# A change to a kernel

A Trainium2 kernel in raw Bass. Each change is traced through the code before it is run; then its result is given, and at the end why.

## The inputs

From the reference program:

~~~python
kernel_name = 'mk_decoder_preln_d1_seqx_r4_27b6a4'
~~~

The reference program's inputs, by name, type and shape:

~~~text
x: float32 [64, 128, 256]
ctx_1024: float32 [64, 128, 256]
fside_Bx1xSxS2_0: float32 [64, 1, 128, 128]
L0_attn_Wq: float32 [256, 256]
L0_attn_bq: float32 [256]
L0_attn_Wk: float32 [256, 256]
L0_attn_bk: float32 [256]
L0_attn_Wv: float32 [256, 256]
L0_attn_bv: float32 [256]
L0_attn_Wo: float32 [256, 256]
L0_attn_bo: float32 [256]
L0_xattn_Wq: float32 [1024, 256]
L0_xattn_Wk: float32 [1024, 256]
L0_xattn_Wv: float32 [1024, 256]
L0_xattn_Wo: float32 [256, 1024]
L0_ffn_w1: float32 [1024, 256]
L0_ffn_b1: float32 [1024]
L0_ffn_w2: float32 [256, 1024]
L0_ffn_b2: float32 [256]
~~~

## The kernel

This version passes the check below. Parts that the changes do not touch are left out, as marked.

~~~python
from contextlib import ExitStack
import concourse.bass as bass
from concourse import mybir
F32 = mybir.dt.float32
F32R = mybir.dt.float32r
F16 = mybir.dt.float16
BF16 = mybir.dt.bfloat16
ALU = mybir.AluOpType
ACT = mybir.ActivationFunctionType
AX = mybir.AxisListType.X
RMAX = bass.bass_isa.ReduceOp.max
P = 128
D = 256
DT = D // P
# ... lines 15 to 17 left out
DH = 64
# ... lines 19 to 22 left out
QUAD = 4
QUADS = 2 * HEADS // QUAD
VW = DH + 2
# ... lines 26 to 29 left out
QP = 127.0
MIN_RANGE = 1e-6
# ... lines 32 to 43 stand in the diff
    eng.wait_ge(sem, value)
def split_products(pe, out, lhs, rhs, last=True, first=True):
    pe.matmul(out, lhs[HI], rhs[HI], start=first, stop=False)
    pe.matmul(out, lhs[HI], rhs[LO], start=False, stop=False)
    return pe.matmul(out, lhs[LO], rhs[HI], start=False, stop=last)
def prepare_weights(nc, dram, keep, psum):
    with ExitStack() as ctx:
        def sb(name, shape, dt=F32):
            return ctx.enter_context(nc.sbuf_tensor(name, shape, dt))
        def sem(name):
            return ctx.enter_context(nc.semaphore(name))
# ... lines 55 to 84 left out
        def _(sp):
            for n in ("Wq", "Wk", "Wv", "Wo"):
                sp.dma_start(attn_w[n][:], dram["attn_" + n].rearrange("(t p) e -> p t e", p=P)).then_inc(attn_loaded, 16)
            for n in ("Wq", "Wk", "Wv"):
                sp.dma_start(cross[n][:], dram["xattn_" + n].rearrange("(t p) d -> p t d", p=P)).then_inc(cross_loaded, 16)
            sp.dma_start(cross_o[:], dram["xattn_Wo"].rearrange("(t p) e -> p t e", p=P)).then_inc(cross_loaded, 16)
            sp.wait_ge(bias_loaded, 16 * 6)
        @block.gpsimd
        def _(pool):
            pool.memset(keep["ident"][:], 0.0).then_inc(ident_zero, 1)
# ... lines 95 to 127 left out
        def _(pe):
            ident = keep["ident"]
            def begin(n):
                if n >= 4:
                    pe.wait_ge(job_done, n - 3)
                return bank_of(n)
# ... lines 134 to 197 left out
        def _(dve):
# ... lines 199 to 231 left out
            def quantise(k, w):
# ... lines 233 to 236 left out
                dve.reciprocal(winv[:, k:k + 1], keep["w_scale"][:, k:k + 1]).then_inc(scale_step, 1)
                dve.wait_ge(scale_step, 2 * k + 2)
                dve.tensor_scalar(w[:], w[:], winv[:, k:k + 1], MAGIC, ALU.mult, ALU.add).then_inc(quant_step, 1)
# ... lines 240 to 261 left out
def attentions(nc, dram, keep, psum, x2_dram):
    with ExitStack() as ctx:
        def sb(name, shape, dt=F32):
            return ctx.enter_context(nc.sbuf_tensor(name, shape, dt))
        def sem(name):
            return ctx.enter_context(nc.semaphore(name))
        x_in = sb("x_in", [P, 2, D])
        ctx_in = sb("ctx_in", [P, 2, D])
        x_bias = sb("x_bias", [P, 2, D])
# ... lines 271 to 274 left out
        v_fold = sb("v_fold", [P, 2, 2, D], F32R)
# ... lines 276 to 291 left out
        probs = sb("probs", [P, 2, P])
# ... lines 293 to 296 left out
        xn1_t = sb("xn1_t", [P, 2, DT, 2 * P], F32R)
        row_rq = sb("row_rq", [P, 2])
# ... lines 299 to 301 left out
        rstd = sb("rstd", [P, 2])
        stats1 = sb("stats1", [P, 2, 6])
# ... lines 304 to 310 stand in the diff
        k_stack = sb("k_stack", [P, 2, 2, ET, 2 * P], F16)
        v_nat = sb("v_nat", [P, 2, 2, HEADS, VW], F16)
        mask = sb("mask", [P, 2, P])
        scores = sb("scores", [P, 2, QUAD, P])
        score_max = sb("score_max", [P, 2, QUAD])
        neg_max = sb("neg_max", [P, 2, QUAD])
# ... lines 317 to 323 stand in the diff
        sc_bank = lambda q: psum[:, 2 + q % 2, :]
        et_bank = lambda q: psum[:, 4 + q % 2, :]
# ... lines 326 to 332 stand in the diff
        et_full, et_hi, et_free = sem("et_full"), sem("et_hi"), sem("et_free")
        bj_full, bj_hi, bj_free = sem("bj_full"), sem("bj_hi"), sem("bj_free")
        stats_x, moments_x, eps_x, rstd_x, xn_ready = (sem(n) for n in ("stats_x", "moments_x", "eps_x", "rstd_x", "xn_ready"))
        stats_x1, moments_x1, eps_x1, rstd_x1, xn1_ready = (sem(n) for n in ("stats_x1", "moments_x1", "eps_x1", "rstd_x1", "xn1_ready"))
# ... lines 337 to 341 left out
        scores_ready, exp_ready, den_ready = sem("scores_ready"), sem("exp_ready"), sem("den_ready")
        fj = lambda i, k: i * FJ + (k + 1)
        fj_his = lambda i, k: i * len(WITH_HI) + (WITH_HI.index(k) + 1)
        bj = lambda j, name: j * BJ + (BACK.index(name) + 1)
        bj_his = lambda j, c: j * 4 + (c + 1)
        quad = lambda j, q: j * QUADS + (q + 1)
        hilo = lambda t, *at: (t[(slice(None), HI, *at)], t[(slice(None), LO, *at)])
        tok = lambda b: slice(b * P, (b + 1) * P)
        tile = lambda t: slice(t * P, (t + 1) * P)
        block = ctx.enter_context(nc.Block())
        @block.sync
        def _(sp):
            x_pairs = dram["x"].rearrange("(i b) s d -> i s b d", b=2)
# ... lines 355 to 362 stand in the diff
                    sp.dma_start(x_in[:], x_pairs[i + 1]).then_inc(x_loaded, 16)
# ... lines 364 to 374 stand in the diff
                        wait_apart(sp, sc_full, quad(j, 7))
                    for part in (HI, LO):
                        for parity in range(2):
# ... lines 378 to 392 stand in the diff
            sp.dma_start(ctx_in[:], ctx_pairs[0]).then_inc(ctx_loaded, 16)
            for b in range(2):
                sp.dma_start(mask[:, b, :], mask_rows[0, b]).then_inc(mask_loaded[b], 16)
            body(0, True, False, True)
            with sp.Fori(1, PAIRS - 1) as i:
# ... lines 398 to 400 left out
            for b in range(2):
                wait_apart(sp, x2_free[b], 16 * (PAIRS + 1))
        @block.gpsimd
        def _(pool):
            def reciprocal_deviation(i, moments_done, mom, ve, eps_done, out, done):
                wait_apart(pool, moments_done, i + 1)
                pool.tensor_scalar(ve[:], mom[:, :, 1], EPS, None, ALU.add).then_inc(eps_done, 1)
                pool.wait_ge(eps_done, i + 1)
                pool.tensor_tensor(out[:], ve[:], keep["half"], ALU.pow).then_inc(done, 1)
            def body(i, front, back):
                if front:
                    reciprocal_deviation(i, moments_x, moments, var_eps, eps_x, rstd, rstd_x)
                if back:
                    if not front:
                        pool.wait_ge(bj_free, bj(i - 2, "out1") + FREE)
                    wait_apart(pool, fj_free, fj(i - 1, J_AO) + FREE)
# ... lines 417 to 428 left out
        def _(pe):
            ident = keep["ident"][:]
# ... lines 431 to 440 stand in the diff
                    bank = begin(k)
# ... lines 442 to 455 stand in the diff
                def x_transpose():
                    pe.wait_ge(xn_ready, i + 1)
                    transpose_pair(J_X, xn)
                def fold_query():
# ... lines 460 to 470 stand in the diff
                    for b in range(2):
# ... lines 472 to 508 stand in the diff
                    for h in range(QUAD):
                        t, parity = t0 + h // 2, h % 2
                        for part in (HI, LO):
                            mm = pe.matmul(bank[:, tile(h)], q_stack[:, parity, t, tok(b)],
                                           k_stack[:, part, parity, t, tok(b)], start=(part == HI), stop=(part == LO))
                    mm.then_inc(sc_full, 1)
                def exp_transpose(q):
                    pe.wait_ge(exp_ready, quad(j, q))
                    pe.wait_ge(et_free, quad(j, q))
                    for h in range(QUAD):
                        mm = pe.transpose(et_bank(q)[:, tile(h)], expd[:, q % 2, h, :], ident)
                    mm.then_inc(et_full, 1)
                def back_begin(name):
                    k = BACK.index(name)
                    pe.wait_ge(bj_free, bj(j, name))
                    return bj_bank(k)
                def weigh(q):
                    b = q // QUAD
                    pe.wait_ge(et_free, quad(j, q) + FREE)
                    pe.wait_ge(fj_free, fj(j, (J_VV1, J_VV3)[b]) + FREE)
                    bank = back_begin(f"pv{q}")
                    for h in range(QUAD):
                        head = QUAD * (q % QUAD) + h
                        mm = split_products(pe, bank[:, h * VW:(h + 1) * VW], hilo(exp_t[:, q % 2], h),
                                            hilo(v_nat, b, head))
                    mm.then_inc(bj_full, 1)
                def heads_transpose(c):
# ... lines 536 to 542 stand in the diff
                    bank = back_begin(f"out{b}")
                    for kt in range(ET):
# ... lines 545 to 620 stand in the diff
            with pe.Fori(1, PAIRS) as i:
                body(i, True, True)
            body(PAIRS, False, True)
        def landing(k):
            bank = fj_bank(k)
            pair = bank.rearrange("p (t s) -> p t s", t=2)
            if k == J_CTX:
                return ctx_t, (), pair
            if k == J_X:
                return xn_t, (), pair
# ... lines 631 to 644 stand in the diff
        @block.scalar
        def _(act):
            def body(i, front, back):
                j = i - 1
                def hi(k):
# ... lines 650 to 657 stand in the diff
                                                ACT.Identity, bias=keep["g_bias"][:, t:t + 1])
# ... lines 659 to 665 stand in the diff
                        op = act.activation(expd[:, q % 2, h, :], scores[:, q % 2, h, :], ACT.Exp,
                                            bias=neg_max[:, q % 2, h:h + 1])
                    op.then_inc(exp_ready, 1)
                def exp_hi(q):
                    act.wait_ge(et_full, quad(j, q))
                    act.activation(exp_t[:, q % 2, HI], et_bank(q).rearrange("p (h s) -> p h s", h=QUAD),
                                   ACT.Copy).then_inc(et_hi, 1)
                def heads_hi(c):
                    act.wait_ge(bj_full, bj(j, f"ct{c}"))
                    act.activation(heads_t[:, HI, 4 * (c % 2):4 * (c % 2) + 4, :],
                                   bj_bank(BACK.index(f"ct{c}")).rearrange("p (t s) -> p t s", t=4),
                                   ACT.Copy).then_inc(bj_hi, 1)
                def self_softmax():
                    act.wait_ge(softmax_in, i + 1)
                    for b in range(2):
                        for k, (src, dst, scale) in enumerate(((win_in, win_e, 1.0), (sparse_in, sparse_e, 1.0),
                                                               (comp_in, comp_e, 1.0 / GROUP))):
# ... lines 683 to 745 stand in the diff
            body(PAIRS, False, True)
        @block.vector
        def _(dve):
            dve.memset(v_nat[:, HI, :, :, DH:DH + 1], 1.0)
            dve.memset(v_nat[:, HI, :, :, DH + 1:VW], 0.0)
            dve.memset(v_nat[:, LO, :, :, DH:VW], 0.0)
            dve.memset(start[:, 0:1], 0.0).then_inc(fj_free, FREE)
            dve.memset(start[:, 1:2], 0.0).then_inc(sc_free, FREE)
            dve.memset(start[:, 2:3], 0.0).then_inc(et_free, FREE)
# ... lines 755 to 760 stand in the diff
                    dve.wait_ge(fj_hi, fj_his(i, k))
                    if k == J_G:
                        for t in range(DT):
                            op = dve.scalar_tensor_tensor(g_t[:, LO, t, :], fj_bank(k)[:, t * 2 * P:(t + 1) * 2 * P],
                                                          keep["g_bias"][:, t:t + 1], g_t[:, HI, t, :].bitcast(F32),
                                                          ALU.add, ALU.subtract)
                    else:
                        dst, at, src = landing(k)
# ... lines 769 to 778 stand in the diff
                    op.then_inc(stats_done, 1)
# ... lines 780 to 783 left out
                def normalise(src, mom, rs, rstd_done, dst, done):
# ... lines 785 to 788 left out
                    op.then_inc(done, 1)
                def add_mask(q):
                    b = q // QUAD
                    if q % QUAD == 0:
                        wait_apart(dve, mask_loaded[b], 16 * (j + 1))
                    wait_apart(dve, sc_full, quad(j, q))
                    for h in range(QUAD):
                        op = dve.tensor_tensor_reduce(scores[:, q % 2, h, :], sc_bank(q)[:, tile(h)], mask[:, b, :],
                                                      1.0, NEG, ALU.add, ALU.max, score_max[:, q % 2, h:h + 1])
                    op.then_inc(sc_free, 1)
                def negate_max(q):
                    dve.wait_ge(sc_free, quad(j, q) + FREE)
                    dve.tensor_scalar(neg_max[:, q % 2, :], score_max[:, q % 2, :], -1.0, None,
                                      ALU.mult).then_inc(scores_ready, 1)
# ... lines 803 to 825 stand in the diff
                    dve.tensor_tensor(heads_t[:, LO, at, :], bj_bank(BACK.index(f"ct{c}")).rearrange("p (t s) -> p t s", t=4),
                                      heads_t[:, HI, at, :].bitcast(F32), ALU.subtract).then_inc(bj_free, 1)
                def raw_scores():
                    dve.wait_ge(rq_ready, i * 2 + 2)
                    dve.wait_ge(fj_full, fj(i, J_RAW))
                    for b in range(2):
# ... lines 832 to 838 stand in the diff
                            wait_apart(dve, fj_free, fj(i, J_RAW) + FREE)
                        else:
                            wait_apart(dve, top_out, i * 16 + (2 * (r - 1) + b + 1))
                        dve.max(top8[:, b, :], (raw if r == 0 else left)[:, b, :]).then_inc(top_found, 1)
                    for b in range(2):
                        wait_apart(dve, top_found, i * 16 + (2 * r + b + 1))
                        dve.match_replace(left[:, b, :], top8[:, b, :], (raw if r == 0 else left)[:, b, :],
                                          NEG).then_inc(top_out, 1)
                def window_and_compressed():
                    wait_apart(dve, fj_free, fj(i, J_RAW) + FREE)
                    for b in range(2):
                        dve.tensor_tensor_reduce(win_in[:, b, :], raw[:, b, :], keep["causal"][:], 1.0, NEG,
                                                 ALU.add, ALU.max, maxes[:, b, 0:1])
                    dve.tensor_reduce(comp_in[:], raw[:].rearrange("p b (g f) -> p b g f", f=GROUP), AX,
                                      ALU.add).then_inc(comp_ready, 1)
                    dve.wait_ge(comp_ready, i + 1)
                    dve.tensor_reduce(maxes[:, :, 2], comp_in[:], AX, ALU.max)
                def sparse():
                    dve.wait_ge(top_out, i * 16 + 16)
                    dve.scalar_tensor_tensor(sparse_in[:], left[:], NEG, raw[:], ALU.is_equal,
                                             ALU.mult).then_inc(sparse_ready, 1)
                    dve.wait_ge(sparse_ready, i + 1)
                    dve.tensor_reduce(maxes[:, :, 1], sparse_in[:], AX, ALU.max).then_inc(max_ready, 1)
                    dve.wait_ge(max_ready, i + 1)
                    dve.tensor_tensor(neg_maxes[:], maxes[:], keep["negs"][:], ALU.mult).then_inc(softmax_in, 1)
                def mix():
                    dve.wait_ge(softmax_exp, i + 1)
                    dve.reciprocal(inv_sums[:], sums[:]).then_inc(inv_ready, 1)
                    dve.wait_ge(inv_ready, i + 1)
                    dve.tensor_tensor(weights[:], inv_sums[:], keep["third"][:], ALU.mult).then_inc(weights_ready, 1)
                    dve.wait_ge(weights_ready, i + 1)
                    for b in range(2):
                        dve.tensor_scalar(mix_a[:, b, :], win_e[:, b, :], weights[:, b, 0:1], None,
                                          ALU.mult).then_inc(mix_a_ready, 1)
                    for b in range(2):
                        dve.wait_ge(mix_a_ready, i * 2 + (b + 1))
                        dve.scalar_tensor_tensor(mix_b[:, b, :], sparse_e[:, b, :], weights[:, b, 1:2], mix_a[:, b, :],
                                                 ALU.mult, ALU.add).then_inc(mix_b_ready, 1)
                    for b in range(2):
                        dve.wait_ge(mix_b_ready, i * 2 + (b + 1))
                        dve.scalar_tensor_tensor(probs[:, b, :].rearrange("p (g f) -> p g f", f=GROUP),
                                                 comp_e[:, b, :].unsqueeze(2).to_broadcast([P, P // GROUP, GROUP]),
                                                 weights[:, b, 2:3], mix_b[:, b, :].rearrange("p (g f) -> p g f", f=GROUP),
                                                 ALU.mult, ALU.add).then_inc(probs_ready, 1)
                def first_residual():
                    dve.wait_ge(x_bias_ready, i + 1)
                    if back:
# ... lines 886 to 892 stand in the diff
                    dve.wait_ge(x2_free[b], 16 * (j + 1))
                    if b == 1:
                        dve.wait_ge(x1_kept, j + 1)
                    dve.tensor_tensor(x2[:, b, :], bj_bank(BACK.index(f"out{b}"))[:, 0:D],
                                      x1[:, 0, :] if b == 0 else x1_old[:], ALU.add).then_inc(bj_free, 1)
# ... lines 898 to 980 stand in the diff
            with dve.Fori(1, PAIRS) as i:
                body(i, True, True)
            body(PAIRS, False, True)
def feed_forward(nc, keep, psum, x2_dram, out_dram):
    with ExitStack() as ctx:
        def sb(name, shape, dt=F32):
            return ctx.enter_context(nc.sbuf_tensor(name, shape, dt))
        def sem(name):
            return ctx.enter_context(nc.semaphore(name))
# ... lines 990 to 1035 left out
        def _(sp):
            def load(g):
                sp.dma_start(x_load[:], x2_groups[g]).then_inc(loaded, 16)
            load(0)
            with sp.Fori(1, GROUPS) as g:
                wait_apart(sp, norm_done, g)
                load(g)
            def reload(n, side):
                sp.dma_start(x_again[:, side], x2_groups[n]).then_inc(again_loaded[side], 16)
            reload(0, 0)
            reload(1, 1)
            def store(n):
                wait_apart(sp, acc_free, GB * (n + 2))
# ... lines 1049 to 1143 left out
            dve.tensor_copy(ident16[:], keep["ident"][:]).then_inc(ident_done, 1)
# ... lines 1145 to 1225 left out
def decoder_layer(nc, dram, out_dram):
    with ExitStack() as ctx:
        def sb(name, shape, dt=F32):
            return ctx.enter_context(nc.sbuf_tensor(name, shape, dt))
        x2_dram = nc.dram_tensor("x2_residual", (NB, P, D), F32, kind="Internal").ap()
        psum = ctx.enter_context(nc.psum_tensor("banks", [P, 8, 512], F32))
        keep = {
            "ident": sb("ident", [P, P]),
            "w1_q": sb("w1_q", [P, DT, INNER], BF16),
            "w2_q": sb("w2_q", [P, ET, D], BF16),
            "w_scale": sb("w_scale", [P, 2]),
            "b1_col": sb("b1_col", [P, ET]),
# ... lines 1238 to 1241 left out
        with ExitStack() as inner:
            def weight(name, shape, dt=F32):
                keep[name] = inner.enter_context(nc.sbuf_tensor(name, shape, dt))
# ... lines 1245 to 1277 left out
~~~

## The check

Each version is built for the chip and then run in the instruction-level simulator with its race detector on. The run must end, and the outputs must be finite and agree with the reference within bounds. A version can fail by a data race, a semaphore race, a deadlock, NaN or inf, wrong values, a read of memory that it has not written, or a refusal by the build. The simulator fills memory that was never written with NaN and refuses most reads of bytes that still belong to an earlier tile.

## Change 1, to the kernel above

~~~diff
--- before.py
+++ after.py
@@ -32,12 +32,21 @@
 MAGIC = 12582912.0
 HI, LO = 0, 1
 FREE = 2
-(J_CTX, J_X, J_G, J_V0, J_V1, J_RAW, J_K0, J_K1, J_K2, J_K3, J_VV0, J_PT0, J_PT1, J_VV1, J_AO,
- J_X1, J_VV2, J_VV3, J_Q0, J_Q1, J_Q2, J_Q3) = range(22)
+(J_X1, J_CTX, J_Q0, J_X, J_Q1, J_G, J_V0, J_Q2, J_V1, J_RAW, J_Q3, J_K0, J_K1, J_K2, J_K3, J_VV0, J_VV1,
+ J_PT0, J_PT1, J_VV2, J_AO, J_VV3) = range(22)
 FJ = 22
+J_Q = (J_Q0, J_Q1, J_Q2, J_Q3)
+J_VV = (J_VV0, J_VV1, J_VV2, J_VV3)
+OF_LAST_PAIR = (J_X1, *J_Q)
 WITH_HI = [k for k in range(FJ) if k not in (J_RAW, J_AO)]
-BACK = ["pv0", "pv1", "ct0", "pv2", "pv3", "ct1", "out0", "pv4", "pv5", "ct2", "pv6", "pv7", "ct3", "out1"]
+BACK = ["pv0", "pv1", "pv2", "ct0", "pv3", "ct1", "pv4", "pv5", "out0", "pv6", "ct2", "pv7", "ct3", "out1"]
 BJ = len(BACK)
+def steps(k, jobs, front, back):
+    has = lambda m: back if m in OF_LAST_PAIR else front
+    at, n = jobs.index(k), 1
+    while at - n >= 0 and not has(jobs[at - n]):
+        n += 1
+    return n
 def wait_apart(eng, sem, value):
     value = value if isinstance(value, int) else eng.to_reg(value)
     eng.wait_ge(sem, 1)
@@ -304,7 +313,7 @@
         moments1 = sb("moments1", [P, 2, 2])
         var_eps1 = sb("var_eps1", [P, 2])
         rstd1 = sb("rstd1", [P, 2])
-        start = sb("start", [P, 6])
+        start = sb("start", [P, 10])
         q_t = sb("q_t", [P, 2, ET, 2 * P], F16)
         k_t = sb("k_t", [P, 2, ET, 2 * P], F16)
         q_stack = sb("q_stack", [P, 2, ET, 2 * P], F16)
@@ -317,7 +326,7 @@
         expd = sb("expd", [P, 2, QUAD, P])
         exp_t = sb("exp_t", [P, 2, 2, QUAD, P], F16)
         inv_den = sb("inv_den", [P, 2, QUAD])
-        heads_out = sb("heads_out", [P, 2 * QUAD * DH])
+        heads_out = sb("heads_out", [P, 2, 2 * QUAD * DH])
         heads_t = sb("heads_t", [P, 2, ET, P], F32R)
         x2 = sb("x2", [P, 2, D])
         fj_bank = lambda k: psum[:, k % 2, :]
@@ -326,7 +335,8 @@
         bj_bank = lambda k: psum[:, 6 + k % 2, :]
         x_loaded, ctx_loaded = sem("x_loaded"), sem("ctx_loaded")
         mask_loaded = [sem("mask_loaded0"), sem("mask_loaded1")]
-        q_stacked, k_stacked = sem("q_stacked"), sem("k_stacked")
+        q_stacked = [sem(f"q_stacked{n}") for n in range(4)]
+        k_stacked = sem("k_stacked")
         x2_free = [sem("x2_free0"), sem("x2_free1")]
         fj_full, fj_hi, fj_free = sem("fj_full"), sem("fj_hi"), sem("fj_free")
         sc_full, sc_free = sem("sc_full"), sem("sc_free")
@@ -355,8 +365,16 @@
             ctx_pairs = dram["ctx"].rearrange("(i b) s d -> i s b d", b=2)
             mask_rows = dram["mask"].rearrange("(i b) one s k -> i b (one s) k", b=2)
             x2_rows = x2_dram.rearrange("(i b) s d -> i b s d", b=2)
+            def stack_queries(i, n):
+                wait_apart(sp, fj_free, fj(i, J_Q[n]) + FREE)
+                for part in (HI, LO):
+                    for parity in range(2):
+                        sp.dma_start(q_stack[64 * part:64 * part + 64, parity, 2 * n:2 * n + 2],
+                                     q_t[64 * parity:64 * parity + 64, part, 2 * n:2 * n + 2]).then_inc(q_stacked[n], 16)
             def body(i, front, back, prefetch):
                 j = i - 1
+                if back:
+                    stack_queries(i, 0)
                 if prefetch:
                     wait_apart(sp, xn_ready, i + 1)
                     wait_apart(sp, x_bias_ready, i + 1)
@@ -364,11 +382,11 @@
                     wait_apart(sp, fj_full, fj(i, J_CTX))
                     sp.dma_start(ctx_in[:], ctx_pairs[i + 1]).then_inc(ctx_loaded, 16)
                 if back:
+                    for n in range(1, 4):
+                        stack_queries(i, n)
                     if front:
                         wait_apart(sp, sc_free, quad(j, 3) + FREE)
                         sp.dma_start(mask[:, 0, :], mask_rows[i, 0]).then_inc(mask_loaded[0], 16)
-                    wait_apart(sp, bj_free, bj(j, "out0") + FREE)
-                    sp.dma_start(x2_rows[j, 0], x2[:, 0, :]).then_inc(x2_free[0], 16)
                 if front:
                     wait_apart(sp, fj_free, fj(i, J_K3) + FREE)
                     if back:
@@ -378,15 +396,12 @@
                             for half in range(2):
                                 sp.dma_start(k_stack[64 * half:64 * half + 64, part, parity],
                                              k_t[64 * parity:64 * parity + 64, part]).then_inc(k_stacked, 16)
-                    if back:
+                if back:
+                    wait_apart(sp, bj_free, bj(j, "out0") + FREE)
+                    sp.dma_start(x2_rows[j, 0], x2[:, 0, :]).then_inc(x2_free[0], 16)
+                    if front:
                         wait_apart(sp, sc_free, quad(j, 7) + FREE)
                         sp.dma_start(mask[:, 1, :], mask_rows[i, 1]).then_inc(mask_loaded[1], 16)
-                    wait_apart(sp, fj_free, fj(i, J_Q3) + FREE)
-                    for part in (HI, LO):
-                        for parity in range(2):
-                            sp.dma_start(q_stack[64 * part:64 * part + 64, parity],
-                                         q_t[64 * parity:64 * parity + 64, part]).then_inc(q_stacked, 16)
-                if back:
                     wait_apart(sp, bj_free, bj(j, "out1") + FREE)
                     sp.dma_start(x2_rows[j, 1], x2[:, 1, :]).then_inc(x2_free[1], 16)
             sp.dma_start(x_in[:], x_pairs[0]).then_inc(x_loaded, 16)
@@ -431,10 +446,10 @@
             def body(i, front, back):
                 j = i - 1
                 def begin(k):
-                    pe.wait_ge(fj_free, fj(i, k))
+                    pe.wait_ge(fj_free, fj(i, k) - max(0, steps(k, range(FJ), front, back) - 2))
                     return fj_bank(k)
-                def done(mm):
-                    mm.then_inc(fj_full, 1)
+                def done(mm, k):
+                    mm.then_inc(fj_full, steps(k, range(FJ), front, back))
                 def evacuated(k):
                     pe.wait_ge(fj_free, fj(i, k) + FREE)
                 def transpose_pair(k, src):
@@ -442,14 +457,14 @@
                     for dt in range(DT):
                         for b in range(2):
                             mm = pe.transpose(bank[:, tile(2 * dt + b)], src[:, b, tile(dt)], ident)
-                    done(mm)
+                    done(mm, k)
                 def project(k, out_tiles, w, src):
                     bank = begin(k)
                     for m, mt in enumerate(out_tiles):
                         for kt in range(DT):
                             mm = split_products(pe, bank[:, m * 2 * P:(m + 1) * 2 * P], hilo(w, kt, tile(mt)),
                                                 hilo(src, kt), first=(kt == 0), last=(kt == DT - 1))
-                    done(mm)
+                    done(mm, k)
                 def context_transpose():
                     pe.wait_ge(ctx_loaded, 16 * (i + 1))
                     transpose_pair(J_CTX, ctx_in)
@@ -460,11 +475,11 @@
                     evacuated(J_X)
                     project(J_G, range(DT), keep["fold_qk"], xn_t)
                 def fold_value(b):
-                    bank = begin(J_V0 + b)
+                    bank = begin(J_V0 if b == 0 else J_V1)
                     for kt in range(DT):
                         mm = split_products(pe, bank[:, 0:FW], hilo(xn_t, kt, tok(b)), hilo(keep["fold_vo"], kt),
                                             first=(kt == 0), last=(kt == DT - 1))
-                    done(mm)
+                    done(mm, J_V0 if b == 0 else J_V1)
                 def raw_scores():
                     evacuated(J_G)
                     bank = begin(J_RAW)
@@ -472,37 +487,39 @@
                         for kt in range(DT):
                             mm = split_products(pe, bank[:, b * 2 * P:(b + 1) * 2 * P], hilo(g_t, kt, tok(b)),
                                                 hilo(xn_t, kt), first=(kt == 0), last=(kt == DT - 1))
-                    done(mm)
+                    done(mm, J_RAW)
                 def keys(n):
                     project(J_K0 + n, (2 * n, 2 * n + 1), keep["cross_Wk"], ctx_t)
-                def values(k, b, half):
+                def values(n):
+                    k, b, half = J_VV[n], n // 2, n % 2
                     bank = begin(k)
                     for kt in range(DT):
                         mm = split_products(pe, bank, hilo(ctx_t, kt, tok(b)),
                                             hilo(keep["cross_Wv"], kt, slice(half * 512, half * 512 + 512)),
                                             first=(kt == 0), last=(kt == DT - 1))
-                    done(mm)
+                    done(mm, k)
                 def probs_transpose(b):
                     pe.wait_ge(probs_ready, i * 2 + (b + 1))
                     bank = begin(J_PT0 + b)
-                    done(pe.transpose(bank[:, 0:P], probs[:, b, :], ident))
+                    done(pe.transpose(bank[:, 0:P], probs[:, b, :], ident), J_PT0 + b)
                 def attend():
                     evacuated(J_PT1)
                     bank = begin(J_AO)
                     for b in range(2):
                         mm = split_products(pe, bank[:, b * D:(b + 1) * D], hilo(probs_t, b), hilo(v_fold, b))
-                    done(mm)
+                    done(mm, J_AO)
                 def x1_transpose():
-                    pe.wait_ge(xn1_ready, i + 1)
+                    pe.wait_ge(xn1_ready, i)
                     transpose_pair(J_X1, xn1)
                 def queries(n):
                     if n == 0:
                         evacuated(J_X1)
-                    project(J_Q0 + n, (2 * n, 2 * n + 1), keep["cross_Wq"], xn1_t)
+                    project(J_Q[n], (2 * n, 2 * n + 1), keep["cross_Wq"], xn1_t)
                 def score(q):
                     if q == 0:
-                        pe.wait_ge(q_stacked, j * 64 + 64)
                         pe.wait_ge(k_stacked, j * 128 + 128)
+                    if q < 4:
+                        pe.wait_ge(q_stacked[q], i * 64 + 64)
                     b, t0 = q // QUAD, 2 * (q % QUAD)
                     pe.wait_ge(sc_free, quad(j, q))
                     bank = sc_bank(q)
@@ -536,7 +553,7 @@
                     pe.wait_ge(bj_free, bj(j, f"pv{2 * c + 1}") + FREE)
                     bank = back_begin(f"ct{c}")
                     for t in range(4):
-                        mm = pe.transpose(bank[:, tile(t)], heads_out[:, tile(t)], ident)
+                        mm = pe.transpose(bank[:, tile(t)], heads_out[:, c % 2, tile(t)], ident)
                     mm.then_inc(bj_full, 1)
                 def output(b):
                     pe.wait_ge(bj_free, bj(j, f"ct{2 * b + 1}") + FREE)
@@ -545,76 +562,83 @@
                         mm = split_products(pe, bank[:, 0:D], hilo(heads_t, kt), hilo(keep["cross_Wo"], kt),
                                             first=(kt == 0), last=(kt == ET - 1))
                     mm.then_inc(bj_full, 1)
+                if back:
+                    x1_transpose()
                 if front:
                     context_transpose()
                 if back:
-                    score(0)
-                    score(1)
+                    queries(0)
                 if front:
                     x_transpose()
+                if back:
+                    queries(1)
+                if front:
                     fold_query()
                     fold_value(0)
+                if back:
+                    queries(2)
+                if front:
                     fold_value(1)
                     raw_scores()
+                if back:
+                    score(0)
+                    queries(3)
+                    score(1)
+                if front:
                     keys(0)
                 if back:
                     exp_transpose(0)
+                    score(2)
+                if front:
+                    keys(1)
+                if back:
                     exp_transpose(1)
-                if front:
-                    keys(1)
-                if back:
-                    score(2)
+                    weigh(0)
                     score(3)
-                    weigh(0)
+                if front:
+                    keys(2)
+                if back:
+                    exp_transpose(2)
                     weigh(1)
-                if front:
-                    keys(2)
-                if back:
+                    score(4)
+                if front:
+                    keys(3)
+                if back:
+                    exp_transpose(3)
+                    weigh(2)
                     heads_transpose(0)
-                if front:
-                    keys(3)
-                if back:
-                    exp_transpose(2)
-                    exp_transpose(3)
-                    score(4)
                     score(5)
-                    weigh(2)
+                    exp_transpose(4)
                     weigh(3)
+                if front:
+                    values(0)
+                if back:
                     heads_transpose(1)
+                    score(6)
+                    exp_transpose(5)
+                    weigh(4)
+                if front:
+                    values(1)
+                if back:
+                    score(7)
+                    exp_transpose(6)
+                    weigh(5)
                     output(0)
-                if front:
-                    values(J_VV0, 0, 0)
-                if back:
-                    exp_transpose(4)
-                    exp_transpose(5)
-                    score(6)
-                    score(7)
+                    exp_transpose(7)
+                    weigh(6)
+                    heads_transpose(2)
                 if front:
                     probs_transpose(0)
                     probs_transpose(1)
                 if back:
-                    weigh(4)
-                    weigh(5)
-                if front:
-                    values(J_VV1, 0, 1)
+                    weigh(7)
+                if front:
+                    values(2)
                     attend()
                 if back:
-                    heads_transpose(2)
-                    exp_transpose(6)
-                    exp_transpose(7)
-                if front:
-                    x1_transpose()
-                if back:
-                    weigh(6)
-                    weigh(7)
-                if front:
-                    values(J_VV2, 1, 0)
-                if back:
                     heads_transpose(3)
                 if front:
-                    values(J_VV3, 1, 1)
-                    for n in range(4):
-                        queries(n)
+                    values(3)
                 if back:
                     output(1)
             body(0, True, False)
@@ -631,14 +655,15 @@
             if k == J_X1:
                 return xn1_t, (), pair
             if k in (J_V0, J_V1):
-                return v_fold, (k - J_V0,), bank[:, 0:D]
+                return v_fold, (int(k == J_V1),), bank[:, 0:D]
             if J_K0 <= k <= J_K3:
                 return k_t, (slice(2 * (k - J_K0), 2 * (k - J_K0) + 2),), pair
-            if J_Q0 <= k <= J_Q3:
-                return q_t, (slice(2 * (k - J_Q0), 2 * (k - J_Q0) + 2),), pair
+            if k in J_Q:
+                n = J_Q.index(k)
+                return q_t, (slice(2 * n, 2 * n + 2),), pair
             if k in (J_PT0, J_PT1):
                 return probs_t, (k - J_PT0,), bank[:, 0:P]
-            n = (J_VV0, J_VV1, J_VV2, J_VV3).index(k)
+            n = J_VV.index(k)
             half = HEADS // 2
             return (v_nat, (n // 2, slice(half * (n % 2), half * (n % 2) + half), slice(0, DH)),
                     bank.rearrange("p (h d) -> p h d", d=DH))
@@ -650,8 +675,8 @@
                     act.wait_ge(fj_full, fj(i, k))
                     if k == J_K0 and back:
                         act.wait_ge(k_stacked, i * 128)
-                    if k == J_Q0 and back:
-                        act.wait_ge(q_stacked, i * 64)
+                    if k in J_Q:
+                        act.wait_ge(q_stacked[J_Q.index(k)], i * 64)
                     if k == J_G:
                         for t in range(DT):
                             op = act.activation(g_t[:, HI, t, :], fj_bank(k)[:, t * 2 * P:(t + 1) * 2 * P],
@@ -659,7 +684,7 @@
                     else:
                         dst, at, src = landing(k)
                         op = act.activation(hilo(dst, *at)[HI], src, ACT.Copy)
-                    op.then_inc(fj_hi, 1)
+                    op.then_inc(fj_hi, steps(k, WITH_HI, front, back))
                 def exponential(q):
                     act.wait_ge(scores_ready, quad(j, q))
                     for h in range(QUAD):
@@ -683,63 +708,73 @@
                             op = act.activation(dst[:, b, :], src[:, b, :], ACT.Exp, bias=neg_maxes[:, b, k:k + 1],
                                                 scale=scale, accum_out=sums[:, b, k:k + 1])
                     op.then_inc(softmax_exp, 1)
+                if back:
+                    hi(J_X1)
                 if front:
                     hi(J_CTX)
                 if back:
-                    exponential(0)
-                    exponential(1)
+                    hi(J_Q0)
                 if front:
                     hi(J_X)
+                if back:
+                    hi(J_Q1)
+                if front:
                     hi(J_G)
                     hi(J_V0)
+                if back:
+                    hi(J_Q2)
+                if front:
                     hi(J_V1)
+                if back:
+                    exponential(0)
+                    hi(J_Q3)
+                    exponential(1)
+                if front:
                     hi(J_K0)
                 if back:
                     exp_hi(0)
+                    exponential(2)
+                if front:
+                    hi(J_K1)
+                if back:
                     exp_hi(1)
-                if front:
-                    hi(J_K1)
-                if back:
-                    exponential(2)
                     exponential(3)
                 if front:
                     hi(J_K2)
                 if back:
+                    exp_hi(2)
+                    exponential(4)
+                if front:
+                    hi(J_K3)
+                if back:
+                    exp_hi(3)
                     heads_hi(0)
-                if front:
-                    hi(J_K3)
-                if back:
-                    exp_hi(2)
-                    exp_hi(3)
-                    exponential(4)
                     exponential(5)
+                    exp_hi(4)
+                if front:
+                    hi(J_VV0)
                 if back:
                     heads_hi(1)
-                if front:
-                    hi(J_VV0)
-                if back:
-                    exp_hi(4)
+                    exponential(6)
                     exp_hi(5)
-                    exponential(6)
+                if front:
+                    hi(J_VV1)
+                if back:
                     exponential(7)
+                    exp_hi(6)
                 if front:
                     self_softmax()
+                if back:
+                    exp_hi(7)
+                    heads_hi(2)
+                if front:
                     hi(J_PT0)
                     hi(J_PT1)
-                    hi(J_VV1)
-                if back:
-                    heads_hi(2)
-                    exp_hi(6)
-                    exp_hi(7)
-                if front:
-                    hi(J_X1)
                     hi(J_VV2)
                 if back:
                     heads_hi(3)
                 if front:
                     hi(J_VV3)
-                    for n in range(4):
-                        hi(J_Q0 + n)
             body(0, True, False)
             with act.Fori(1, PAIRS) as i:
                 body(i, True, True)
@@ -755,6 +790,8 @@
             dve.memset(start[:, 3:4], 0.0).then_inc(bj_free, FREE)
             for b in range(2):
                 dve.memset(start[:, 4 + b:5 + b], 0.0).then_inc(x2_free[b], 16)
+            for n in range(4):
+                dve.memset(start[:, 6 + n:7 + n], 0.0).then_inc(q_stacked[n], 64)
             def body(i, front, back):
                 j = i - 1
                 def lo(k):
@@ -769,10 +806,11 @@
                         hi = hilo(dst, *at)[HI]
                         hi = hi.bitcast(F32) if dst.dtype == F32R else hi
                         if k in (J_V0, J_V1):
-                            dve.tensor_scalar(row_rq[:, k - J_V0:k - J_V0 + 1], fj_bank(k)[:, D:D + 1],
+                            b = int(k == J_V1)
+                            dve.tensor_scalar(row_rq[:, b:b + 1], fj_bank(k)[:, D:D + 1],
                                               keep["qk_bias"][:], None, ALU.add).then_inc(rq_ready, 1)
                         op = dve.tensor_tensor(hilo(dst, *at)[LO], src, hi, ALU.subtract)
-                    op.then_inc(fj_free, 1)
+                    op.then_inc(fj_free, steps(k, range(FJ), front, back))
                 def statistics(src, st, stats_done, mom, moments_done):
                     for b in range(2):
                         op = dve.bn_stats(st[:, b, :], src[:, b, :])
@@ -803,23 +841,21 @@
                 def add_masks(q):
                     add_mask(q)
                     negate_max(q)
-                    add_mask(q + 1)
-                    negate_max(q + 1)
                 def exp_lo(q):
                     dve.wait_ge(et_hi, quad(j, q))
                     dve.tensor_tensor(exp_t[:, q % 2, LO], et_bank(q).rearrange("p (h s) -> p h s", h=QUAD),
                                       exp_t[:, q % 2, HI], ALU.subtract).then_inc(et_free, 1)
+                def pv_view(q):
+                    return bj_bank(BACK.index(f"pv{q}"))[:, 0:QUAD * VW].rearrange("p (h w) -> p h w", w=VW)
+                def row_sums(q):
+                    dve.wait_ge(bj_full, bj(j, f"pv{q}"))
+                    dve.reciprocal(inv_den[:, q % 2, :], pv_view(q)[:, :, DH]).then_inc(den_ready, 1)
                 def divide(q):
-                    views = [bj_bank(BACK.index(f"pv{n}"))[:, 0:QUAD * VW].rearrange("p (h w) -> p h w", w=VW)
-                             for n in (q, q + 1)]
-                    for n, view in enumerate(views):
-                        dve.wait_ge(bj_full, bj(j, f"pv{q + n}"))
-                        dve.reciprocal(inv_den[:, n, :], view[:, :, DH]).then_inc(den_ready, 1)
-                    for n, view in enumerate(views):
-                        dve.wait_ge(den_ready, quad(j, q + n))
-                        dve.tensor_tensor(heads_out[:, n * QUAD * DH:(n + 1) * QUAD * DH].rearrange("p (h d) -> p h d", d=DH),
-                                          view[:, :, 0:DH], inv_den[:, n, :].unsqueeze(2).to_broadcast([P, QUAD, DH]),
-                                          ALU.mult).then_inc(bj_free, 1)
+                    dve.wait_ge(den_ready, quad(j, q))
+                    at = slice((q % 2) * QUAD * DH, (q % 2 + 1) * QUAD * DH)
+                    dve.tensor_tensor(heads_out[:, (q // 2) % 2, at].rearrange("p (h d) -> p h d", d=DH),
+                                      pv_view(q)[:, :, 0:DH], inv_den[:, q % 2, :].unsqueeze(2).to_broadcast([P, QUAD, DH]),
+                                      ALU.mult).then_inc(bj_free, 1)
                 def heads_lo(c):
                     dve.wait_ge(bj_hi, bj_his(j, c))
                     at = slice(4 * (c % 2), 4 * (c % 2) + 4)
@@ -832,7 +868,7 @@
                         at = b * 2 * P + b * P
                         op = dve.tensor_scalar(raw[:, b, :], fj_bank(J_RAW)[:, at:at + P], row_rq[:, b:b + 1],
                                                1.0 / 16.0, ALU.add, ALU.mult)
-                    op.then_inc(fj_free, 1)
+                    op.then_inc(fj_free, steps(J_RAW, range(FJ), front, back))
                 def top_round(r):
                     for b in range(2):
                         if r == 0:
@@ -886,7 +922,7 @@
                         dve.wait_ge(x1_kept, i)
                     dve.wait_ge(fj_full, fj(i, J_AO))
                     dve.tensor_tensor(x1[:].rearrange("p b d -> p (b d)"), fj_bank(J_AO),
-                                      x_bias[:].rearrange("p b d -> p (b d)"), ALU.add).then_inc(fj_free, 1)
+                                      x_bias[:].rearrange("p b d -> p (b d)"), ALU.add).then_inc(fj_free, steps(J_AO, range(FJ), front, back))
                     dve.wait_ge(fj_free, fj(i, J_AO) + FREE)
                 def second_residual(b):
                     dve.wait_ge(bj_full, bj(j, f"out{b}"))
@@ -898,83 +934,125 @@
                 if front:
                     dve.wait_ge(x_loaded, 16 * (i + 1))
                     statistics(x_in, stats, stats_x, moments, moments_x)
+                if back:
+                    lo(J_X1)
+                if front:
                     lo(J_CTX)
-                if back:
-                    add_masks(0)
-                if front:
                     normalise(x_in, moments, rstd, rstd_x, xn, xn_ready)
+                if back:
+                    lo(J_Q0)
+                if front:
                     lo(J_X)
+                if back:
+                    lo(J_Q1)
+                if front:
                     lo(J_G)
                     lo(J_V0)
+                if back:
+                    lo(J_Q2)
+                if front:
                     lo(J_V1)
                     raw_scores()
                     top_round(0)
+                if back:
+                    add_masks(0)
+                    lo(J_Q3)
+                if front:
+                    window_and_compressed()
+                if back:
+                    add_masks(1)
+                if front:
                     lo(J_K0)
+                    top_round(1)
                 if back:
                     exp_lo(0)
+                    add_masks(2)
+                if front:
+                    top_round(2)
+                if back:
                     exp_lo(1)
                 if front:
-                    window_and_compressed()
-                    top_round(1)
                     lo(J_K1)
                 if back:
-                    add_masks(2)
+                    row_sums(0)
+                    add_masks(3)
                     divide(0)
                 if front:
-                    top_round(2)
+                    top_round(3)
+                if back:
+                    exp_lo(2)
+                if front:
                     lo(J_K2)
                 if back:
+                    row_sums(1)
+                    add_masks(4)
+                    divide(1)
+                if front:
+                    top_round(4)
+                if back:
+                    exp_lo(3)
+                    row_sums(2)
+                if front:
+                    lo(J_K3)
+                if back:
+                    divide(2)
+                    add_masks(5)
                     heads_lo(0)
                 if front:
-                    lo(J_K3)
-                    top_round(3)
-                if back:
-                    exp_lo(2)
-                    exp_lo(3)
-                    add_masks(4)
-                    divide(2)
+                    top_round(5)
+                if back:
+                    exp_lo(4)
+                    row_sums(3)
+                    add_masks(6)
+                    divide(3)
+                if front:
+                    lo(J_VV0)
+                    top_round(6)
+                if back:
                     heads_lo(1)
-                if front:
-                    top_round(4)
+                    exp_lo(5)
+                    row_sums(4)
+                if front:
+                    top_round(7)
+                if back:
+                    divide(4)
+                if front:
+                    lo(J_VV1)
+                if back:
+                    add_masks(7)
+                if front:
+                    sparse()
+                if back:
+                    exp_lo(6)
+                    row_sums(5)
+                    divide(5)
+                if front:
+                    mix()
                 if back:
                     second_residual(0)
-                if front:
-                    lo(J_VV0)
-                    top_round(5)
-                if back:
-                    exp_lo(4)
-                    exp_lo(5)
-                    add_masks(6)
-                if front:
-                    top_round(6)
-                    top_round(7)
-                    sparse()
-                    mix()
+                    exp_lo(7)
+                    row_sums(6)
+                if front:
                     lo(J_PT0)
+                if back:
+                    divide(6)
+                    heads_lo(2)
+                if front:
                     lo(J_PT1)
                 if back:
-                    divide(4)
-                if front:
-                    lo(J_VV1)
+                    row_sums(7)
+                if front:
+                    lo(J_VV2)
+                if back:
+                    divide(7)
+                if front:
                     first_residual()
                     statistics(x1, stats1, stats_x1, moments1, moments_x1)
                 if back:
-                    heads_lo(2)
-                    exp_lo(6)
-                    exp_lo(7)
-                if front:
+                    heads_lo(3)
+                if front:
+                    lo(J_VV3)
                     normalise(x1, moments1, rstd1, rstd_x1, xn1, xn1_ready)
-                    lo(J_X1)
-                if back:
-                    divide(6)
-                if front:
-                    lo(J_VV2)
-                if back:
-                    heads_lo(3)
-                if front:
-                    lo(J_VV3)
-                    for n in range(4):
-                        lo(J_Q0 + n)
                 if back:
                     second_residual(1)
             body(0, True, False)
~~~

### Trace

1. The diff, hunk by hunk.
- Constants: the `J_*` job numbers are permuted, `BACK` is reordered, and `steps` is added.
- SBUF: `start` grows to 10 columns and `heads_out` gains a slot dimension.
- Semaphores: `q_stacked` becomes four semaphores, each preloaded with 64 by a memset.
- SP: `stack_queries` replaces the single q block; mask and x2 stores move.
- PE: `begin`/`done` use `steps`; x1 transpose and queries move to the next trip; scores, weighs and transposes interleave anew.
- `landing`: the indices for V, Q and VV change.
- ACT: the order changes and `fj_hi` increments by `steps`.
- DVE: `divide` splits into `row_sums` and `divide`, `add_masks` covers one quad, and the order changes.

2. Do the `fj` counts hold when jobs are skipped?
- Trip 0 has no X1 or Q jobs. CTX (k=1) adds 2, so `fj_free` goes 2 → 4. X (k=3) waits 4 in bank 1, where CTX was, and adds 2 → 6. G (k=5) waits 6 and makes 8. V0 waits 7, V1 waits 9, RAW waits 10, and K0 waits 12 after RAW has made 12.
- A middle trip has steps of 1, and `begin(k)` means job k-2 is freed.
- The last trip, relative to 22i: X1 gives 3, Q0 (+2) 5, Q1 (+2) 7. Q2 has steps 3 and waits 8-1 = 7, then makes 10. Q3 waits 11-1 = 10.
- PE and DVE both walk the jobs in the order of `range(22)`. ACT walks `WITH_HI`, where the last Q3 adds 2 to reach index 9. The counts close.

3. Are the query tiles ordered?
- `score(q)` reads tiles 2(q%4) and 2(q%4)+1, which is n = q%4. It waits `q_stacked[q]` at `i * 64 + 64`; for i=1 that is 128, the preload 64 plus four DMAs of 16.
- `hi(J_Q)` waits `i * 64`, so 64 at i=1, met by the memset alone. The DMAs come after `fj_free`, which DVE raises after that memset.
- Overwriting `q_stack` in the next trip follows `queries(n)` of that trip, which PE issues after `score(7)`; the Trainium skill's TensorE page says matmuls complete in program order. Closed.

4. Are the two-slot buffers safe?
- `scores[q % 2]`: `add_masks(2)` follows `exp_lo(0)`, and `exp_lo(0)` needs `et_hi`, hence `et_full`, hence `exp_ready` of quad 0. The same pairing holds up to `add_masks(7)` after `exp_lo(5)`.
- `expd`: `exponential(2)` follows `exp_hi(0)`, and so on up to `exponential(7)` after `exp_hi(5)`.
- `exp_t`: PE issues `exp_transpose(2)` after `weigh(0)`, and `exp_transpose(7)` after `weigh(5)`.
- `v_nat`: `values(0)` follows `weigh(3)`, and `values(2)` follows `weigh(7)`.
- `heads_out`: `divide(4)` into slot 0 follows `heads_lo(0)`.
- `inv_den`: `row_sums(2)` waits for pv2, whose bank needed pv0 freed by `divide(0)`.
No race is found here.

5. `bj` order. BACK is pv0, pv1, pv2, ct0, pv3, ct1, pv4, pv5, out0, pv6, ct2, pv7, ct3, out1. PE issues them in that order. DVE frees by `divide` 0, 1, 2, `heads_lo(0)`, `divide(3)`, `heads_lo(1)`, `divide` 4, 5, `second_residual(0)`, `divide(6)`, `heads_lo(2)`, `divide(7)`, `heads_lo(3)`, `second_residual(1)`: the same order. Counts alone are consistent.

6. Does a queue block ahead of the work that another queue needs? Take i=1, j=0.
- `add_masks(0)` needs `score(0)`, which needs q_stacked[0] and the k_stack of trip 0. Available.
- `add_masks(1)` needs `score(1)`; PE reaches it after `queries(3)`, with no wait on later DVE work.
- `add_masks(2)` needs `score(2)`, after `exp_transpose(0)`. Available.
- `add_masks(3)` stands before `divide(0)`. `score(3)` follows `weigh(0)`, which needs `exp_lo(0)` and a fresh bank. Available.
- `add_masks(4)` stands before `divide(1)`. `score(4)` follows `weigh(1)`, which takes the second bank, free at the start. Available.
- `add_masks(5)` stands after `divide(2)`. `score(5)` follows `heads_transpose(0)`, which wants pv1 freed; `divide(1)` has run. Available.

7. The next one is `add_masks(6)`. The DVE lines are, in order:
`exp_lo(4)`, `row_sums(3)`, `add_masks(6)`, `divide(3)`.
The PE lines are, in order:
`exp_transpose(4)`, `weigh(3)`, `values(0)`, `heads_transpose(1)`, `score(6)`.
- `add_mask(6)` executes `wait_apart(dve, sc_full, quad(j, 6))`, which is 7 at j=0. `sc_full` reaches 6 with scores 0 to 5; only `score(6)` makes it 7.
- `heads_transpose(1)` begins with `pe.wait_ge(bj_free, bj(j, f"pv{2 * c + 1}") + FREE)`. For c=1 that is pv3, BACK index 4, so 5 + 2 = 7.
- `bj_free` starts at 2, and pv0, pv1, pv2 and ct0 bring it to 6. The seventh comes only from the `bj_free` increment in `divide(3)`, which DVE issues after `add_masks(6)`.

8. Could anything break the circle? Could `score(6)` pass `heads_transpose(1)`? PE's stream meets the wait first; the only reordering the Trainium skill gives is LDWEIGHTS pulled ahead of matmuls, and `score(6)` comes after an unmet wait. Could another engine raise `bj_free`? The printed increments are the initial memset and the DVE frees. Could `row_sums(3)` free pv3? It increments `den_ready` only. `heads_lo(1)` comes later still. The circle stands: DVE waits for `score(6)`, PE for `divide(3)`.

9. Remaining places. ACT meanwhile stops at `heads_hi(1)` or earlier, and SP at the K3 block waiting `sc_full` of quad 7; both are followers. The circle does not depend on `front`, so every back trip has it, the first being i=1.

10. Weighing. The bookkeeping of jobs, banks and slots closes and no earlier race or wrong read was found. The circle between `add_masks(6)`/`divide(3)` on DVE and `heads_transpose(1)`/`score(6)` on PE is certain on every schedule. The forecast is a hang in trip i=1, before any output is written.

Verdict before the run: it deadlocks (chance of passing: 3 in 100).

### Result

The version deadlocked.

~~~text
DeadlockException: Deadlock detected!
simulate(): machine quiescent with 16 timeline(s) still parked — deadlock:
  core 0 I-1258: parked on SemWait { wait: SyncWait { sync_type: semaphore, id: 139, ant_name: Some("bj_free"), wait_mode: sem_ge_reg, wait_value: None, wait_reg: Some("PE_tmp_1254") }, receive_overhead_ns: 12 }
  core 0 I-2067: parked on SemWait { wait: SyncWait { sync_type: semaphore, id: 137, ant_name: Some("bj_full"), wait_mode: sem_ge_reg, wait_value: None, wait_reg: Some("Activation_tmp_2064") }, receive_overhead_ns: 8 }
  core 0 I-2717: parked on SemWait { wait: SyncWait { sync_type: semaphore, id: 132, ant_name: Some("sc_full"), wait_mode: sem_ge_reg, wait_value: None, wait_reg: Some("DVE_tmp_2643") }, receive_overhead_ns: 7 }
[cut]
~~~

## Trying a fix

Step 7 found it: the message's PE wait on `bj_free` (139) fits 7 at `heads_transpose(1)`, its DVE wait on `sc_full` (132) fits 7 in `add_mask(6)`; ACT's `bj_full` follows. Values are unprinted and the message is cut. `divide(3)` must precede `add_masks(6)`.

~~~diff
--- before.py
+++ after.py
@@ -1004,6 +1004,6 @@
                     exp_lo(4)
                     row_sums(3)
+                    divide(3)
                     add_masks(6)
-                    divide(3)
                 if front:
                     lo(J_VV0)
~~~

`divide(3)` needs only `row_sums(3)`; it brings `bj_free` to 7, PE passes `heads_transpose(1)`, and `score(6)` feeds `add_masks(6)`. The order of frees is unchanged and `add_masks(6)` still follows `exp_lo(4)`, so `scores` and `neg_max` stay guarded. Walking quads 6 and 7 and the last trip finds no second circle. The risk left is a race or a wrong count that the hang hid, partly in left-out lines. Chance of passing: 85 in 100.

The patched version passed the check.

The pass confirms that freeing pv3 before masking quad 6 ends the hang, and that the reordered trips hid no further fault that the check can see; the patched version was not run on a chip. It is a cure: two calls trade places, with no wait added and no part of the change lost. What it gives up is only that quad 6 is masked after the division of quad 3.

## Why change 1 failed

The rule that decides the case is that a blocked wait holds everything behind it in its own queue. The Trainium skill's TensorE page gives VectorE a strict FIFO queue and keeps matmuls in program order, and its page on debugging hangs names unsatisfiable waits as a cause. A chip would hang too (not run).

Before the change, PE issued `score(6)` after `output(0)`, and DVE masked quad 6 after `second_residual(0)`, long after pv3 was freed.

The trace in hindsight. Step 7 decided it, and its counts hold: `sc_full` 6 against 7 on DVE, `bj_free` 6 against 7 on PE. Step 8 rightly excludes `row_sums(3)`. The counts of step 2 (K0 waits 12; last-trip Q2 waits 7, makes 10) and of step 3 (128 = 64 + 64) also hold.

ACT parked on `bj_full` fits step 9's "`heads_hi(1)` or earlier"; the SP entry is not in the printed part. The pass of the patched version bears out in the simulator that steps 2 to 6 passed over no further fault the check can see. Step 8 spoke only for the printed increments of `bj_free`, while some lines of the Pool queue are left out; PE parked on `bj_free` shows that no left-out line raised it far enough.

To carry over. When a change interleaves two chains over in-order queues, check each wait on one engine against the increments that stand behind it there: here the free of pv3 was placed after a wait for a score that PE issues only once pv3 is free.
